# A change to a kernel

A Trainium2 kernel in Tile. Each change is traced through the code before it is run; then its result is given, and at the end why.

## The inputs

The reference program's inputs, by name, type and shape:

~~~text
L0_attn_hidden_states: float32 [8, 256, 256]
L0_attn_Wq: float32 [2048, 256]
L0_attn_Wk: float32 [2048, 256]
L0_attn_Wv: float32 [4096, 256]
L0_attn_Wo: float32 [256, 4096]
L0_attn_Wq_conv: float32 [2048, 128, 4]
L0_attn_bq_conv: float32 [2048]
L0_attn_Wk_conv: float32 [2048, 128, 4]
L0_attn_bk_conv: float32 [2048]
L0_attn_Wg: float32 [16, 256]
L0_attn_bg: float32 [16]
L0_attn_Wb: float32 [16, 256]
L0_attn_bb: float32 [16]
L0_ffn_gate_w: float32 [256, 7]
L0_ffn_expert_bias: float32 [7]
L0_ffn_shared_w1: float32 [1, 256, 256]
L0_ffn_shared_w2: float32 [1, 128, 256]
L0_ffn_routed_w1: float32 [7, 256, 256]
L0_ffn_routed_w2: float32 [7, 128, 256]
L1_attn_w_qkv: float32 [768, 256]
L1_attn_w_swiglu: float32 [2048, 256]
L1_attn_w_out: float32 [256, 1024]
L1_ffn_gate_w: float32 [8, 256]
L1_ffn_w1: float32 [8, 176, 256]
L1_ffn_w2: float32 [8, 176, 256]
L1_ffn_w3: float32 [8, 256, 176]
L1_ffn_sw1: float32 [352, 256]
L1_ffn_sw2: float32 [352, 256]
L1_ffn_sw3: float32 [256, 352]
L2_attn_wq: float32 [256, 256]
L2_attn_bq: float32 [256]
L2_attn_wk: float32 [256, 256]
L2_attn_bk: float32 [256]
L2_attn_wv: float32 [256, 256]
L2_attn_bv: float32 [256]
L2_attn_wo: float32 [256, 256]
L2_attn_bo: float32 [256]
L2_ffn_Wsh_up: float32 [2, 256, 128]
L2_ffn_Wsh_down: float32 [2, 128, 256]
L2_ffn_Wrt_up: float32 [16, 256, 128]
L2_ffn_Wrt_down: float32 [16, 128, 256]
L2_ffn_W_router: float32 [256, 16]
L3_attn_Wq: float32 [16, 256]
L3_attn_Wk: float32 [16, 256]
L3_attn_Wog: float32 [256, 256]
L3_attn_Wig: float32 [256, 256]
L3_attn_g_weight: float32 [256]
L3_ffn_W_router: float32 [8, 256]
L3_ffn_W_sgate: float32 [1, 256]
L3_ffn_Ws_gate_up: float32 [256, 1408]
L3_ffn_Ws_down: float32 [704, 256]
L3_ffn_We_gate_up: float32 [8, 256, 352]
L3_ffn_We_down: float32 [8, 176, 256]
~~~

## The kernel

This version passes the check below. Parts that the changes do not touch are left out, as marked.

~~~python
from contextlib import ExitStack
import numpy as np
import concourse.bass as bass
import concourse.tile as tile
from concourse import mybir
from concourse._compat import with_exitstack
F32 = mybir.dt.float32
I32 = mybir.dt.int32
AF = mybir.ActivationFunctionType
ALU = mybir.AluOpType
AX = mybir.AxisListType
PSUM = bass.MemoryType.PSUM
DRAM = bass.MemoryType.DRAM
P = 128
B, S, D = 8, 256, 256
T = B * S
NT = T // P
NB = T // 512
KD2 = D // P
CAP = T // 7
NEG = -1.0e30
def _constants():
    c = {}
    i = np.arange(P)
    eye = np.eye(P, dtype=np.float32)
    c["ident"] = eye
    c["triu"] = (i[:, None] <= i[None, :]).astype(np.float32)
    c["ones"] = np.ones((P, P), np.float32)
    c["maskneg"] = np.where(i[None, :] <= i[:, None], 0.0, NEG).astype(np.float32)
    c["blk"] = ((i[:, None] <= i[None, :]) & (i[:, None] // 32 == i[None, :] // 32)).astype(np.float32)
    z = np.zeros((P, P), np.float32)
    c["dinit"] = np.concatenate([eye, z, eye, eye, z, eye], 1)
    first = (np.arange(2 * S) % 32 == 0).astype(np.float32)
    c["first"] = np.broadcast_to(first, (P, 2 * S))
    c["later"] = np.broadcast_to(1.0 - first, (P, 2 * S))
    same = (i[:, None] // NT == i[None, :] // NT).astype(np.float32)
    c["same"] = same
    c["before"] = same * (i[:, None] < i[None, :])
    c["qmask"] = np.where((i[:, None] // 8) % 4 == np.arange(4)[None, :], 1.0 / np.sqrt(np.float32(8)), 0.0)
    for e in (7, 8, 16):
        c[f"prio{e}"] = np.broadcast_to(np.tile(e - np.arange(e), NT), (P, NT * e))
    at, n = {}, 0
    for k, v in c.items():
        at[k] = (n, n + v.shape[1])
        n += v.shape[1]
    return np.concatenate([np.asarray(v, np.float32) for v in c.values()], 1), at
_CONST, _AT = _constants()
def _kmaj(w):
    return np.ascontiguousarray(w.reshape(KD2, P, -1).transpose(1, 0, 2))
def _up(mats, rows):
    out = np.zeros((P, rows // P, len(mats), KD2, P), np.float32)
    for m, w in enumerate(mats):
        full = np.zeros((D, rows), np.float32)
        full[:, : w.shape[1]] = w
        out[:, :, m] = full.reshape(KD2, P, rows // P, P).transpose(1, 2, 0, 3)
    return out
def _down(w, rows):
    full = np.zeros((rows, D), np.float32)
    full[: w.shape[0]] = w
    return np.ascontiguousarray(full.reshape(rows // P, P, D).transpose(1, 0, 2))
def _cols(w, n):
    return np.ascontiguousarray(w.reshape(n, P).T)
def _layout(i):
    g = {k: np.asarray(v) for k, v in i.items()}
    a = {"x": g["L0_attn_hidden_states"].reshape(T, D), "const": _CONST}
    cat = np.concatenate
    up = cat([g["L0_ffn_routed_w1"], g["L0_ffn_shared_w1"]], 0)
    a["f0_up"] = _up(
        [up[:, :, 128:].transpose(1, 0, 2).reshape(D, 1024), up[:, :, :128].transpose(1, 0, 2).reshape(D, 1024)], 1024
    )
    a["f0_dn"] = _down(cat([g["L0_ffn_routed_w2"], g["L0_ffn_shared_w2"]], 0).reshape(1024, D), 1024)
    a["f0_r"] = _kmaj(g["L0_ffn_gate_w"])
    a["f0_b"] = g["L0_ffn_expert_bias"].reshape(1, 7)
    hk = 16
    for n in "qk":
        a[f"a0_{n}"] = np.ascontiguousarray(g[f"L0_attn_W{n}"].reshape(hk, P, KD2, P).transpose(0, 3, 2, 1))
        a[f"a0_c{n}"] = np.ascontiguousarray(g[f"L0_attn_W{n}_conv"].reshape(hk, P, P, 4).transpose(0, 2, 3, 1))
        a[f"a0_b{n}"] = _cols(g[f"L0_attn_b{n}_conv"], hk)
    a["a0_v"] = np.ascontiguousarray(g["L0_attn_Wv"].reshape(hk, 256, KD2, P).transpose(0, 3, 2, 1))
    a["a0_o"] = np.ascontiguousarray(g["L0_attn_Wo"].reshape(D, hk, 2, P).transpose(1, 3, 2, 0))
    a["a0_gb"] = _kmaj(cat([g["L0_attn_Wb"], g["L0_attn_Wg"]], 0).T)
    a["a0_bgb"] = cat([g["L0_attn_bb"], g["L0_attn_bg"]]).reshape(32, 1)
    def rows(w):
        return w.reshape(-1, w.shape[-1]).T
    a["f1_up"] = _up(
        [cat([rows(g["L1_ffn_w1"]), g["L1_ffn_sw1"].T], 1), cat([rows(g["L1_ffn_w2"]), g["L1_ffn_sw2"].T], 1)], 1792
    )
    a["f1_dn"] = _down(cat([g["L1_ffn_w3"].transpose(0, 2, 1).reshape(-1, D), g["L1_ffn_sw3"].T], 0), 1792)
    a["f1_r"] = _kmaj(g["L1_ffn_gate_w"].T)
    a["a1_qkv"] = _kmaj(g["L1_attn_w_qkv"].T)
    sw = g["L1_attn_w_swiglu"]
    a["a1_up"] = _up([sw[1024:].T, sw[:1024].T], 1024)
    a["a1_dn"] = _down(g["L1_attn_w_out"].T, 1024)
    a["f2_up"] = _up([cat([g["L2_ffn_Wrt_up"], g["L2_ffn_Wsh_up"]], 0).transpose(1, 0, 2).reshape(D, 2304)], 2304)
    a["f2_dn"] = _down(cat([g["L2_ffn_Wrt_down"], g["L2_ffn_Wsh_down"]], 0).reshape(2304, D), 2304)
    a["f2_r"] = _kmaj(g["L2_ffn_W_router"])
    for n in "qkvo":
        a[f"a2_{n}"] = _kmaj(g[f"L2_attn_w{n}"].T)
    for n in "qk":
        a[f"a2_b{n}"] = _cols(g[f"L2_attn_b{n}"], 2)
    for n in "vo":
        a[f"a2_b{n}"] = g[f"L2_attn_b{n}"].reshape(1, D)
    ge, gs = g["L3_ffn_We_gate_up"], g["L3_ffn_Ws_gate_up"]
    def both(lo_e, hi_e, lo_s, hi_s):
        return cat([ge[:, :, lo_e:hi_e].transpose(1, 0, 2).reshape(D, -1), gs[:, lo_s:hi_s]], 1)
    a["f3_up"] = _up([both(0, 176, 0, 704), both(176, 352, 704, 1408)], 2176)
    a["f3_dn"] = _down(cat([g["L3_ffn_We_down"].reshape(-1, D), g["L3_ffn_Ws_down"]], 0), 2176)
    a["f3_r"] = _kmaj(cat([g["L3_ffn_W_router"], g["L3_ffn_W_sgate"]], 0).T)
    for n in "qk":
        w = np.zeros((D, 32), np.float32)
        w[:, :16] = g[f"L3_attn_W{n}"].T
        a[f"a3_{n}"] = _kmaj(w)
    a["a3_og"] = _kmaj(g["L3_attn_Wog"].T)
    a["a3_ig"] = _kmaj(g["L3_attn_Wig"].T)
    a["a3_g"] = g["L3_attn_g_weight"].reshape(1, D)
    return {k: np.ascontiguousarray(v) for k, v in a.items()}
class Net:
    def __init__(self, ctx, tc, io):
        self.tc, self.nc, self.io = tc, tc.nc, io
        nc = self.nc
        self.const = ctx.enter_context(tc.tile_pool(name="const", bufs=1))
        self.flow = ctx.enter_context(tc.tile_pool(name="flow", bufs=1))
        self.small = ctx.enter_context(tc.tile_pool(name="small", bufs=2))
        self.dram = ctx.enter_context(tc.tile_pool(name="dram", bufs=2, space=DRAM))
        self.psum = None
        self.x = []
        for i in range(NT):
            t = self.flow.tile([P, D], F32, tag=f"x{i}", name=f"x{i}")
            nc.sync.dma_start(t, io["x"][i * P : (i + 1) * P, :])
            self.x.append(t)
        self.c = {}
        for k in ("ident", "prio7", "prio8", "prio16"):
            self.c[k] = self.constant(self.const, k)
    def constant(self, pool, name):
        lo, hi = _AT[name]
        t = pool.tile([P, hi - lo], F32, tag=f"c_{name}", name=f"c_{name}", bufs=1)
        self.nc.sync.dma_start(t, self.io["const"][:, lo:hi])
        return t
    def load(self, pool, name, parts=1):
        src = self.io[name]
        t = pool.tile(list(src.shape), F32, tag=name, name=name, bufs=1)
        n = src.shape[1]
        step = -(-n // parts)
        for lo in range(0, n, step):
            hi = min(n, lo + step)
            self.nc.sync.dma_start(t[:, lo:hi], src[:, lo:hi])
        return t
    def row(self, pool, name):
        src = self.io[name]
        t = pool.tile([P, src.shape[1]], F32, tag=name, name=name, bufs=1)
        self.nc.sync.dma_start(t, src[0, :].partition_broadcast(P))
        return t
    def bank(self, tag, bufs=2):
        return self.psum.tile([P, 512], F32, tag=tag, name=tag, bufs=bufs)
    def rstd(self, out, var, scale, eps):
        nc = self.nc
        nc.vector.tensor_scalar(out, var, scale, eps, ALU.mult, ALU.add)
        nc.scalar.activation(out, out, AF.Sqrt)
        nc.vector.reciprocal(out, out)
    def to_columns(self, tiles, j):
        nc = self.nc
        hT = self.flow.tile([P, KD2, 512], F32, tag=f"hT{j}", name=f"hT{j}")
        for k in range(KD2):
            ps = self.bank("t")
            for q in range(4):
                nc.tensor.transpose(ps[:, q * P : (q + 1) * P], tiles[q][:, k * P : (k + 1) * P], self.c["ident"])
            (nc.vector.tensor_copy if k == 0 else nc.scalar.copy)(hT[:, k, :], ps)
        return hT
    def normed(self, keep=None):
        nc = self.nc
        out = []
        for j in range(NB):
            mv = self.small.tile([P, 4, 2], F32, tag="mv", name="mv")
            for q in range(4):
                st = self.small.tile([P, 6], F32, tag="st", name="st")
                nc.vector.bn_stats(st, self.x[4 * j + q])
                nc.vector.bn_aggr(mv[:, q, :], st)
            rs = self.small.tile([P, 4], F32, tag="rs", name="rs")
            self.rstd(rs, mv[:, :, 1], 1.0, 1e-5)
            tiles = []
            for q in range(4):
                if keep is None:
                    h = self.small.tile([P, D], F32, tag="h", name="h", bufs=5)
                else:
                    h = keep.tile([P, D], F32, tag=f"h{4 * j + q}", name=f"h{4 * j + q}")
                nc.vector.tensor_scalar(h, self.x[4 * j + q], mv[:, q, 0:1], rs[:, q : q + 1], ALU.subtract, ALU.mult)
                tiles.append(h)
            if keep is None:
                out.append(self.to_columns(tiles, j))
            else:
                out.append(tiles)
        return out
    def logits(self, pool, hT, wr):
        nc = self.nc
        n = wr.shape[2]
        ps = self.bank("t")
        for i in range(NT):
            for k in range(KD2):
                nc.tensor.matmul(
                    ps[:, i * n : (i + 1) * n],
                    lhsT=hT[i // 4][:, k, (i % 4) * P : (i % 4 + 1) * P],
                    rhs=wr[:, k, :],
                    start=(k == 0),
                    stop=(k == KD2 - 1),
                )
        lg = pool.tile([P, NT, n], F32, tag="lg", name="lg")
        nc.vector.tensor_copy(lg, ps[:, : NT * n].rearrange("p (i e) -> p i e", e=n))
        return lg
    def softmax(self, pool, lg, e):
        nc = self.nc
        m = pool.tile([P, NT], F32, tag="r_m", name="r_m")
        nc.vector.tensor_reduce(m, lg, AX.X, ALU.max)
        p = pool.tile([P, NT, e], F32, tag="r_p", name="r_p")
        nc.vector.tensor_tensor(p, lg, m.unsqueeze(2).to_broadcast([P, NT, e]), ALU.subtract)
        nc.scalar.activation(p, p, AF.Exp)
        s = pool.tile([P, NT], F32, tag="r_s", name="r_s")
        nc.vector.tensor_reduce(s, p, AX.X, ALU.add)
        nc.vector.reciprocal(s, s)
        nc.vector.tensor_tensor(p, p, s.unsqueeze(2).to_broadcast([P, NT, e]), ALU.mult)
        return p
    def top2(self, pool, p, e, out):
        nc = self.nc
        prio = self.c[f"prio{e}"].rearrange("p (i e) -> p i e", e=e)
        full = [P, NT, e]
        sel = []
        cur = p
        for n in range(2):
            m = pool.tile([P, NT], F32, tag="r_m", name="r_m")
            nc.vector.tensor_reduce(m, cur, AX.X, ALU.max)
            eq = pool.tile(full, F32, tag=f"r_eq{n}", name=f"r_eq{n}")
            nc.vector.tensor_tensor(eq, cur, m.unsqueeze(2).to_broadcast(full), ALU.is_equal)
            nc.vector.tensor_tensor(eq, eq, prio, ALU.mult)
            nc.vector.tensor_reduce(m, eq, AX.X, ALU.max)
            nc.vector.tensor_tensor(eq, eq, m.unsqueeze(2).to_broadcast(full), ALU.is_equal)
            sel.append(eq)
            if n == 0:
                cur = pool.tile(full, F32, tag="r_cur", name="r_cur")
                nc.vector.scalar_tensor_tensor(cur, eq, -2.0, p, ALU.mult, ALU.add)
        nc.vector.tensor_tensor(sel[0], sel[0], sel[1], ALU.add)
        nc.vector.tensor_tensor(out.rearrange("p e i -> p i e"), sel[0], p, ALU.mult)
    def rows_of(self, pool, w, n):
        nc = self.nc
        out = []
        for lo in range(0, n * NT, P):
            r = min(P, n * NT - lo)
            ps = self.bank("t")
            nc.tensor.transpose(ps[:r, :P], w[:, lo : lo + r], self.c["ident"])
            t = pool.tile([P, P], F32, tag="r_rows", name="r_rows")
            nc.vector.tensor_copy(t[:r, :], ps[:r, :P])
            out.append((lo, r, t))
        return out
    def by_token(self, rows, n):
        d = self.dram.tile([n * NT, P], F32, tag="wt", name="wt")
        for lo, r, t in rows:
            self.nc.sync.dma_start(d[lo : lo + r, :], t[:r, :])
        return d.rearrange("(e i) t -> e (i t)", i=NT)
    def glu(self, pool, hT, up, dn, func, weights=None, scale=1.0):
        for j in range(NB):
            self.glu_block(pool, hT[j], j, up, dn, func, weights, scale)
    def glu_block(self, pool, hT, j, up, dn, func, weights, scale):
        nc = self.nc
        nch, nm = up.shape[1], up.shape[2]
        mids = []
        for c in range(nch):
            ps = []
            for m in range(nm):
                t = self.bank("up", 4)
                for k in range(KD2):
                    nc.tensor.matmul(t, lhsT=up[:, c, m, k, :], rhs=hT[:, k, :], start=(k == 0), stop=(k == KD2 - 1))
                ps.append(t)
            mid = pool.tile([P, 512], F32, tag="mid", name="mid", bufs=nch + 4)
            ws = weights(c) if weights else []
            if nm == 1:
                nc.scalar.activation(mid, ps[0], func)
            else:
                act = pool.tile([P, 512], F32, tag="act", name="act", bufs=3)
                nc.scalar.activation(act, ps[0], func)
                nc.vector.tensor_tensor(mid, act, ps[1], ALU.mult)
            if ws:
                wb = pool.tile([P, 512], F32, tag="wb", name="wb", bufs=4)
                for lo, hi, row in ws:
                    nc.sync.dma_start(wb[lo:hi, :], row[j * 512 : (j + 1) * 512].partition_broadcast(hi - lo))
                nc.gpsimd.tensor_tensor(mid, mid, wb, ALU.mult)
            mids.append(mid)
        for q in range(4):
            i = 4 * j + q
            y = self.bank("y")
            for c in range(nch):
                nc.tensor.matmul(
                    y[:, :D], lhsT=mids[c][:, q * P : (q + 1) * P], rhs=dn[:, c, :], start=(c == 0), stop=(c == nch - 1)
                )
            nc.vector.scalar_tensor_tensor(self.x[i], y[:, :D], scale, self.x[i], ALU.mult, ALU.add)
def _moe_rows(d, e, width, shared=None):
    def of(c):
        out, lo = [], 0
        while lo < P:
            n = (c * P + lo) // width
            if n >= e:
                if shared is not None:
                    out.append((lo, P, shared))
                break
            hi = min(P, (n + 1) * width - c * P)
            out.append((lo, hi, d[n, :]))
            lo = hi
        return out
    return of
def ffn0(net, w):
    nc, tc = net.nc, net.tc
    with tc.tile_pool(name="f0", bufs=2, reuse_waits="tile") as pool:
        hT = net.normed()
        E, R = 7, 7 * NT
        lg = net.logits(pool, hT, w["f0_r"])
        nc.vector.tensor_tensor(lg, lg, w["f0_b"].unsqueeze(1).to_broadcast([P, NT, E]), ALU.add)
        aff = pool.tile([P, NT, E], F32, tag="aff", name="aff")
        nc.scalar.activation(aff, lg, AF.Sigmoid)
        score = pool.tile([P, E, NT], F32, tag="score", name="score")
        net.top2(pool, aff, E, score)
        sc = net.rows_of(pool, score.rearrange("p e i -> p (e i)"), E)[0][2][:R, :]
        thr = pool.tile([R, 1], F32, tag="thr", name="thr", bufs=1)
        cand = pool.tile([R, 1], F32, tag="cand", name="cand", bufs=1)
        junk = pool.tile([R, P], F32, tag="junk", name="junk", bufs=1)
        nc.vector.memset(thr, 0.0)
        def total(cnt, m):
            ps = net.bank("t")
            nc.tensor.matmul(ps[:R, 0:1], lhsT=w[m][:R, :R], rhs=cnt, start=True, stop=True)
            return ps[:R, 0:1]
        for bit in range(29, -1, -1):
            nc.vector.tensor_scalar(cand.bitcast(I32), thr.bitcast(I32), 1 << bit, None, ALU.bitwise_or)
            cnt = pool.tile([R, 1], F32, tag="cnt", name="cnt")
            nc.vector.tensor_scalar(junk, sc, cand[:, 0:1], None, ALU.is_ge, ALU.add, accum_out=cnt)
            hit = pool.tile([R, 1], F32, tag="hit", name="hit")
            nc.vector.scalar_tensor_tensor(hit, total(cnt, "same"), CAP - 0.5, cand, ALU.is_ge, ALU.mult)
            nc.vector.tensor_tensor(thr, thr, hit, ALU.max)
        above = pool.tile([R, P], F32, tag="above", name="above", bufs=1)
        equal = pool.tile([R, P], F32, tag="equal", name="equal", bufs=1)
        n_above = pool.tile([R, 1], F32, tag="n_above", name="n_above", bufs=1)
        n_equal = pool.tile([R, 1], F32, tag="n_equal", name="n_equal", bufs=1)
        nc.vector.tensor_scalar(above, sc, thr[:, 0:1], None, ALU.is_gt, ALU.add, accum_out=n_above)
        nc.vector.tensor_scalar(equal, sc, thr[:, 0:1], None, ALU.is_equal, ALU.add, accum_out=n_equal)
        room = pool.tile([R, 1], F32, tag="room", name="room", bufs=1)
        nc.vector.tensor_scalar(room, total(n_above, "same"), -1.0, float(CAP), ALU.mult, ALU.add)
        before = pool.tile([R, 1], F32, tag="before_n", name="before_n", bufs=1)
        nc.vector.tensor_copy(before, total(n_equal, "before"))
        rank = pool.tile([R, P], F32, tag="rank", name="rank", bufs=1)
# ... lines 345 to 348 left out
        wt = pool.tile([R, P], F32, tag="wt_sb", name="wt_sb", bufs=1)
# ... lines 350 to 352 left out
def attn0(net):
    nc, tc = net.nc, net.tc
    HK = 16
    with tc.tile_pool(name="a0", bufs=2, reuse_waits="tile") as pool:
        hT = net.normed()
# ... lines 358 to 361 left out
        gb = pool.tile([32, T], F32, tag="gb", name="gb", bufs=1)
# ... lines 363 to 367 left out
        gd = net.dram.tile([32, T], F32, tag="gd", name="gd")
        nc.sync.dma_start(gd, gb)
        dec = pool.tile([HK, B, 384], F32, tag="dec", name="dec", bufs=1)
# ... lines 371 to 375 left out
        dd = net.dram.tile([HK, B * 384], F32, tag="dd", name="dd")
        nc.sync.dma_start(dd, dec.rearrange("p b t -> p (b t)"))
        pads = []
        for n in range(4):
            t = pool.tile([P, 2, 259], F32, tag=f"pad{n}", name=f"pad{n}", bufs=1)
            nc.gpsimd.memset(t, 0.0)
            pads.append(t)
        for h in range(HK):
            ws = {}
            for n in ("q", "k", "cq", "ck", "v", "o"):
                src = net.io[f"a0_{n}"]
                t = pool.tile(list(src.shape[1:]), F32, tag=f"w{n}", name=f"w{n}")
                nc.sync.dma_start(t, src[h])
                ws[n] = t
            for j in range(NB):
                dbc = pool.tile([P, 768], F32, tag="dbc", name="dbc")
                nc.sync.dma_start(dbc, dd[h, j * 768 : (j + 1) * 768].partition_broadcast(P))
                gbc = pool.tile([P, 512], F32, tag="gbc", name="gbc")
                nc.sync.dma_start(gbc, gd[HK + h, j * 512 : (j + 1) * 512].partition_broadcast(P))
                decay = pool.tile([P, 768], F32, tag="decay", name="decay")
                nc.vector.tensor_tensor_scan(decay, dbc, dinit, 0.0, ALU.mult, ALU.add)
                cols = {}
                for n in "qk":
# ... lines 399 to 414 left out
                    t = pool.tile([P, 512], F32, tag=f"{n}T", name=f"{n}T")
                    nc.scalar.activation(t, pc, AF.Silu, bias=bias[n][:, h : h + 1])
                    cols[n] = t
                v = pool.tile([P, 4, 256], F32, tag="v", name="v")
# ... lines 419 to 431 left out
                for b in range(2):
# ... lines 433 to 441 left out
                    att = pool.tile([P, 384], F32, tag="att", name="att", bufs=3)
# ... lines 443 to 452 left out
                    oT = pool.tile([P, 2, 256], F32, tag="oT", name="oT", bufs=3)
# ... lines 454 to 456 left out
                    for u in range(2):
                        i = 4 * j + 2 * b + u
                        y = net.bank("y")
                        for vb in range(2):
# ... lines 461 to 466 left out
                            )
                        nc.vector.tensor_tensor(net.x[i], y[:, :D], net.x[i], ALU.add)
def ffn1(net, w):
    with net.tc.tile_pool(name="f1", bufs=2, reuse_waits="tile") as pool:
        hT = net.normed()
        E = 8
        lg = net.logits(pool, hT, w["f1_r"])
        p = net.softmax(pool, lg, E)
        comb = pool.tile([P, E, NT], F32, tag="comb", name="comb")
        net.top2(pool, p, E, comb)
        d = net.by_token(net.rows_of(pool, comb.rearrange("p e i -> p (e i)"), E), E)
        net.glu(pool, hT, w["f1_up"], w["f1_dn"], AF.Silu, _moe_rows(d, E, 176), 0.5)
def attn1(net):
    nc, tc = net.nc, net.tc
    EPS = 1.1920929e-07
    with tc.tile_pool(name="a1", bufs=2, reuse_waits="tile") as pool:
        wqkv = net.load(pool, "a1_qkv", parts=2)
        up = net.load(pool, "a1_up", parts=4)
        dn = net.load(pool, "a1_dn", parts=2)
        triu = net.constant(pool, "triu")
        ones = net.constant(pool, "ones")
        with tc.tile_pool(name="a1k", bufs=1, reuse_waits="tile") as keep:
            rows = net.normed(keep)
            qkv, rr = [], []
            for j in range(NB):
                ss = pool.tile([P, 4], F32, tag="ss", name="ss")
                scaled = []
                for q in range(4):
                    h, x = rows[j][q], net.x[4 * j + q]
                    nc.gpsimd.tensor_tensor(x, x, h, ALU.add)
                    junk = pool.tile([P, D], F32, tag="junk", name="junk")
                    nc.scalar.activation(junk, h, AF.Square, accum_out=ss[:, q : q + 1])
                net.rstd(ss, ss, 1.0 / D, EPS)
                for q in range(4):
                    h = pool.tile([P, D], F32, tag="hr", name="hr", bufs=5)
# ... lines 502 to 504 left out
                r = keep.tile([P, 8], F32, tag=f"r{j}", name=f"r{j}")
                for q in range(4):
                    t = keep.tile([P, 768], F32, tag=f"qkv{4 * j + q}", name=f"qkv{4 * j + q}")
# ... lines 508 to 518 left out
                    for n in range(2):
                        junk = pool.tile([P, D], F32, tag="junk", name="junk")
# ... lines 521 to 528 left out
            for j in range(NB):
                outs = []
                last = None
                for q in range(4):
                    i = 4 * j + q
                    t, r = qkv[i], rr[j]
                    w = pool.tile([P, 2, D], F32, tag="w", name="w", bufs=3)
                    nc.scalar.activation(w[:, 1, :], t[:, D : 2 * D], AF.Exp, scale=r[:, 4 + q : 5 + q])
                    eq = pool.tile([P, D], F32, tag="eq", name="eq")
# ... lines 538 to 548 left out
                    y = pool.tile([P, D], F32, tag="yv", name="yv", bufs=5)
                    nc.vector.tensor_tensor(y, cum[:, :D], eq, ALU.mult)
                    outs.append(y)
                yT.append(net.to_columns(outs, j))
        with tc.tile_pool(name="a1g", bufs=2, reuse_waits="tile") as mids:
            net.glu(mids, yT, up, dn, AF.Silu)
def ffn2(net, w):
    with net.tc.tile_pool(name="f2", bufs=2, reuse_waits="tile") as pool:
        hT = net.normed()
        E = 16
        lg = net.logits(pool, hT, w["f2_r"])
        p = net.softmax(pool, lg, E)
        comb = pool.tile([P, E, NT], F32, tag="comb", name="comb")
        net.top2(pool, p, E, comb)
        d = net.by_token(net.rows_of(pool, comb.rearrange("p e i -> p (e i)"), E), E)
        net.glu(pool, hT, w["f2_up"], w["f2_dn"], AF.Gelu, _moe_rows(d, E, P), 0.5)
def attn2(net):
    nc, tc = net.nc, net.tc
    NH, HD = 32, 8
    with tc.tile_pool(name="a2", bufs=2, reuse_waits="tile") as pool:
        hT = net.normed()
        wt = {n: net.load(pool, f"a2_{n}") for n in "qkvo"}
# ... lines 571 to 574 left out
        for j in range(NB):
            qx = pool.tile([P, 2, 4, 512], F32, tag="qx", name="qx")
            kT = pool.tile([P, 2, 512], F32, tag="kT", name="kT")
# ... lines 578 to 594 left out
            v = pool.tile([P, 4, D], F32, tag="v", name="v")
# ... lines 596 to 606 left out
            def scores(b, u, c, r, sums):
# ... lines 608 to 610 left out
                ps = net.psum.tile([P, 4, 256], F32, tag="sc", name="sc", bufs=2)
# ... lines 612 to 621 left out
                mx = pool.tile([P, 4], F32, tag="mx", name="mx", bufs=3)
                nc.vector.tensor_reduce(mx, ps[:, :, :ns], AX.X, ALU.max, negate=True)
                pt = pool.tile([P, 4, 256], F32, tag="pt", name="pt", bufs=3)
# ... lines 625 to 633 left out
            def values(b, u, c, r, pt, po):
                h0 = 16 * c + 4 * r
                pT = []
                for sb in range(u + 1):
                    tp = net.bank("t")
                    for n in range(4):
                        nc.tensor.transpose(
                            tp[:, n * P : (n + 1) * P], pt[:, n, sb * P : (sb + 1) * P], net.c["ident"]
                        )
                    t = pool.tile([P, 512], F32, tag="pT", name="pT", bufs=4)
                    nc.vector.tensor_copy(t, tp)
                    pT.append(t)
                for n in range(4):
                    hs = slice((h0 + n) * HD, (h0 + n + 1) * HD)
                    for sb in range(u + 1):
                        nc.tensor.matmul(
                            po[:, hs],
                            lhsT=pT[sb][:, n * P : (n + 1) * P],
                            rhs=v[:, 2 * b + sb, hs],
                            start=(sb == 0),
                            stop=(sb == u),
                        )
            def finish(b, u, sums, po):
                i = 4 * j + 2 * b + u
                nc.vector.reciprocal(sums, sums)
                o = pool.tile([P, NH, HD], F32, tag="o", name="o")
                nc.vector.tensor_tensor(
                    o,
                    po[:, :D].rearrange("p (h d) -> p h d", d=HD),
                    sums.unsqueeze(2).to_broadcast([P, NH, HD]),
                    ALU.mult,
                )
                of = o.rearrange("p h d -> p (h d)")
                tp = net.bank("t")
                for k in range(KD2):
                    nc.tensor.transpose(tp[:, k * P : (k + 1) * P], of[:, k * P : (k + 1) * P], net.c["ident"])
                oT = pool.tile([P, 256], F32, tag="oT", name="oT")
                nc.scalar.copy(oT, tp[:, :256])
                y = net.bank("y")
                for k in range(KD2):
                    nc.tensor.matmul(
                        y[:, :D], lhsT=oT[:, k * P : (k + 1) * P], rhs=wt["o"][:, k, :], start=(k == 0), stop=(k == 1)
                    )
                nc.gpsimd.tensor_tensor(net.x[i], net.x[i], bo, ALU.add)
                nc.vector.tensor_tensor(net.x[i], y[:, :D], net.x[i], ALU.add)
            before = None
            for b in range(2):
                for u in range(2):
                    sums = pool.tile([P, NH], F32, tag="sums", name="sums")
                    po = net.bank("y")
                    for c in range(2):
                        for r in range(4):
                            pt = scores(b, u, c, r, sums)
                            if before:
                                values(*before[0])
                                if before[1]:
                                    finish(*before[1])
                            before = (b, u, c, r, pt, po), (b, u, sums, po) if c == 1 and r == 3 else None
            values(*before[0])
            finish(*before[1])
def ffn3(net, w):
    nc = net.nc
    with net.tc.tile_pool(name="f3", bufs=2, reuse_waits="tile") as pool:
        hT = net.normed()
        E = 8
        lg = net.logits(pool, hT, w["f3_r"])
        comb = pool.tile([P, E + 1, NT], F32, tag="comb", name="comb")
        nc.scalar.activation(comb[:, E, :], lg[:, :, E], AF.Sigmoid)
        p = net.softmax(pool, lg[:, :, :E], E)
        net.top2(pool, p, E, comb[:, :E, :])
        d = net.by_token(net.rows_of(pool, comb.rearrange("p e i -> p (e i)"), E + 1), E + 1)
        net.glu(pool, hT, w["f3_up"], w["f3_dn"], AF.Silu, _moe_rows(d, E, 176, d[E, :]), 0.5)
def attn3(net):
    nc, tc = net.nc, net.tc
    CH = 32
    NC = S // CH
    with (
        tc.tile_pool(name="a3", bufs=2, reuse_waits="tile") as pool,
        tc.tile_pool(name="a3k", bufs=1, reuse_waits="tile") as keep,
    ):
# ... lines 714 to 717 left out
        first, later = net.constant(keep, "first"), net.constant(keep, "later")
        rows = net.normed(keep)
        hT = [net.to_columns(rows[j], j) for j in range(NB)]
        full = [P, 2, S]
        q = keep.tile(full, F32, tag="q", name="q")
        k = keep.tile(full, F32, tag="k", name="k")
# ... lines 724 to 737 left out
        flat = "p g t -> p (g t)"
        a = keep.tile(full, F32, tag="a", name="a")
        nc.scalar.activation(a, k, AF.Sigmoid, scale=-1.0)
        a1 = keep.tile(full, F32, tag="a1", name="a1")
        nc.gpsimd.tensor_tensor(a1.rearrange(flat), a.rearrange(flat), first, ALU.mult)
        nc.vector.tensor_tensor(a.rearrange(flat), a.rearrange(flat), later, ALU.mult)
        pr = keep.tile(full, F32, tag="pr", name="pr")
# ... lines 745 to 760 left out
        for g in range(2):
            for u in range(2):
                ps = net.bank("t")
                nc.tensor.transpose(ps[:, :P], ku[:, g, u * P : (u + 1) * P], net.c["ident"])
                t = keep.tile([P, P], F32, tag=f"kuT{g}{u}", name=f"kuT{g}{u}")
                nc.vector.tensor_copy(t, ps[:, :P])
                kuT[g, u] = t
        def tile_of(b, u):
            return rows[b // 2][2 * (b % 2) + u]
        state = {}
        zero = keep.tile([P, D], F32, tag="zero", name="zero")
        nc.gpsimd.memset(zero, 0.0)
        for g in range(2):
            state[g, 0] = zero
            for c in range(NC - 1):
# ... lines 776 to 782 left out
                s = keep.tile([P, D], F32, tag=f"s{g}{c}", name=f"s{g}{c}")
# ... lines 784 to 789 left out
        o = keep.tile([P, NT, D], F32, tag="o", name="o")
        ss = keep.tile([P, NT], F32, tag="ss", name="ss")
        for b in range(B):
# ... lines 793 to 798 left out
            att = pool.tile([P, 2, P], F32, tag="att", name="att")
# ... lines 800 to 802 left out
            for u in range(2):
# ... lines 804 to 815 left out
                junk = pool.tile([P, D], F32, tag="junk", name="junk")
                nc.scalar.activation(junk, o[:, i, :], AF.Square, accum_out=ss[:, i : i + 1])
        net.rstd(ss, ss, 1.0 / D, 1e-5)
        for i in range(NT):
            tp = net.bank("t")
            for kk in range(KD2):
                nc.tensor.transpose(tp[:, kk * P : (kk + 1) * P], o[:, i, kk * P : (kk + 1) * P], net.c["ident"])
            oT = pool.tile([P, 256], F32, tag="oT", name="oT")
# ... lines 824 to 835 left out
            sg = pool.tile([P, D], F32, tag="sg", name="sg")
            nc.scalar.activation(sg, go[:, :D], AF.Silu)
            rm = pool.tile([P, D], F32, tag="rm", name="rm")
# ... lines 839 to 841 left out
FFNS, ATTNS = (ffn0, ffn1, ffn2, ffn3), (attn0, attn1, attn2, attn3)
@with_exitstack
def kernel_body(ctx: ExitStack, tc: tile.TileContext, io, out: bass.AP):
    nc = tc.nc
    net = Net(ctx, tc, io)
    for layer in range(4):
        with tc.tile_pool(name=f"l{layer}", bufs=1, reuse_waits="tile") as pool:
            n = f"f{layer}"
            w = {f"{n}_r": net.load(pool, f"{n}_r")}
            if layer == 0:
                w["f0_b"] = net.row(pool, "f0_b")
                w["same"] = net.constant(pool, "same")
                w["before"] = net.constant(pool, "before")
            w[f"{n}_up"] = net.load(pool, f"{n}_up", parts=4)
            w[f"{n}_dn"] = net.load(pool, f"{n}_dn", parts=2)
            for step in range(3):
                with tc.tile_pool(name="psum", bufs=2, space=PSUM, reuse_waits="tile") as net.psum:
                    if step == 1:
                        ATTNS[layer](net)
                    else:
                        FFNS[layer](net, w)
    for i in range(NT):
        nc.sync.dma_start(out[i * P : (i + 1) * P, :], net.x[i])
def kernel(**inputs):
# ... lines 866 to 870 left out
    for name, a in _layout(inputs).items():
        arrays[f"in_{name}_dram"] = a
        io[name] = nc.dram_tensor(f"in_{name}_dram", a.shape, mybir.dt.from_np(a.dtype), kind="ExternalInput").ap()
    out = nc.dram_tensor("out_0_dram", (T, D), F32, kind="ExternalOutput").ap()
# ... lines 875 to 879 left out
~~~

## The check

Each version is built for the chip and then run in the instruction-level simulator with its race detector on. The run must end, and the outputs must be finite and agree with the reference within bounds. A version can fail by a data race, a semaphore race, a deadlock, NaN or inf, wrong values, a read of memory that it has not written, or a refusal by the build. The simulator fills memory that was never written with NaN and refuses most reads of bytes that still belong to an earlier tile. Tile gives a tile its slot at its first write; tiles of one tag take their slots in the order in which the code first writes them, while other ready work may be reordered; a deadlock over slots is found when the kernel is built.

## Change 1, to the kernel above

~~~diff
--- before.py
+++ after.py
@@ -19,6 +19,7 @@
 KD2 = D // P
 CAP = T // 7
 NEG = -1.0e30
+TILES = {e: (2 * T + e * (P - 1)) // P for e in (8, 16)}
 def _constants():
     c = {}
     i = np.arange(P)
@@ -37,6 +38,11 @@
     c["same"] = same
     c["before"] = same * (i[:, None] < i[None, :])
     c["qmask"] = np.where((i[:, None] // 8) % 4 == np.arange(4)[None, :], 1.0 / np.sqrt(np.float32(8)), 0.0)
+    c["below"] = (i[:, None] < i[None, :]).astype(np.float32)
+    c["steps"] = np.broadcast_to(128.0 * np.arange(16), (P, 16))
+    for e in (8, 16):
+        c[f"keep{e}"] = np.broadcast_to(np.tile(np.arange(NT) > 0, e), (P, e * NT))
+        c[f"slot{e}"] = np.broadcast_to(np.repeat(np.arange(TILES[e]), e), (P, TILES[e] * e))
     for e in (7, 8, 16):
         c[f"prio{e}"] = np.broadcast_to(np.tile(e - np.arange(e), NT), (P, NT * e))
     at, n = {}, 0
@@ -58,6 +64,11 @@
     full = np.zeros((rows, D), np.float32)
     full[: w.shape[0]] = w
     return np.ascontiguousarray(full.reshape(rows // P, P, D).transpose(1, 0, 2))
+def _experts(mats):
+    w = np.concatenate(mats, 2)
+    return np.ascontiguousarray(w.reshape(w.shape[0], KD2, P, -1).transpose(2, 0, 1, 3))
+def _experts_down(w, n):
+    return np.ascontiguousarray(w.reshape(w.shape[0], n, -1, D).transpose(2, 0, 1, 3))
 def _cols(w, n):
     return np.ascontiguousarray(w.reshape(n, P).T)
 def _layout(i):
@@ -80,19 +91,19 @@
     a["a0_o"] = np.ascontiguousarray(g["L0_attn_Wo"].reshape(D, hk, 2, P).transpose(1, 3, 2, 0))
     a["a0_gb"] = _kmaj(cat([g["L0_attn_Wb"], g["L0_attn_Wg"]], 0).T)
     a["a0_bgb"] = cat([g["L0_attn_bb"], g["L0_attn_bg"]]).reshape(32, 1)
-    def rows(w):
-        return w.reshape(-1, w.shape[-1]).T
-    a["f1_up"] = _up(
-        [cat([rows(g["L1_ffn_w1"]), g["L1_ffn_sw1"].T], 1), cat([rows(g["L1_ffn_w2"]), g["L1_ffn_sw2"].T], 1)], 1792
-    )
-    a["f1_dn"] = _down(cat([g["L1_ffn_w3"].transpose(0, 2, 1).reshape(-1, D), g["L1_ffn_sw3"].T], 0), 1792)
+    a["f1_eup"] = _experts([g["L1_ffn_w1"].transpose(0, 2, 1), g["L1_ffn_w2"].transpose(0, 2, 1)])
+    a["f1_edn"] = _experts_down(g["L1_ffn_w3"].transpose(0, 2, 1), 2)
+    a["f1_up"] = _up([g["L1_ffn_sw1"].T, g["L1_ffn_sw2"].T], 384)
+    a["f1_dn"] = _down(g["L1_ffn_sw3"].T, 384)
     a["f1_r"] = _kmaj(g["L1_ffn_gate_w"].T)
     a["a1_qkv"] = _kmaj(g["L1_attn_w_qkv"].T)
     sw = g["L1_attn_w_swiglu"]
     a["a1_up"] = _up([sw[1024:].T, sw[:1024].T], 1024)
     a["a1_dn"] = _down(g["L1_attn_w_out"].T, 1024)
-    a["f2_up"] = _up([cat([g["L2_ffn_Wrt_up"], g["L2_ffn_Wsh_up"]], 0).transpose(1, 0, 2).reshape(D, 2304)], 2304)
-    a["f2_dn"] = _down(cat([g["L2_ffn_Wrt_down"], g["L2_ffn_Wsh_down"]], 0).reshape(2304, D), 2304)
+    a["f2_eup"] = _experts([g["L2_ffn_Wrt_up"]])
+    a["f2_edn"] = _experts_down(g["L2_ffn_Wrt_down"], 1)
+    a["f2_up"] = _up([g["L2_ffn_Wsh_up"].transpose(1, 0, 2).reshape(D, 256)], 256)
+    a["f2_dn"] = _down(g["L2_ffn_Wsh_down"].reshape(256, D), 256)
     a["f2_r"] = _kmaj(g["L2_ffn_W_router"])
     for n in "qkvo":
         a[f"a2_{n}"] = _kmaj(g[f"L2_attn_w{n}"].T)
@@ -101,10 +112,10 @@
     for n in "vo":
         a[f"a2_b{n}"] = g[f"L2_attn_b{n}"].reshape(1, D)
     ge, gs = g["L3_ffn_We_gate_up"], g["L3_ffn_Ws_gate_up"]
-    def both(lo_e, hi_e, lo_s, hi_s):
-        return cat([ge[:, :, lo_e:hi_e].transpose(1, 0, 2).reshape(D, -1), gs[:, lo_s:hi_s]], 1)
-    a["f3_up"] = _up([both(0, 176, 0, 704), both(176, 352, 704, 1408)], 2176)
-    a["f3_dn"] = _down(cat([g["L3_ffn_We_down"].reshape(-1, D), g["L3_ffn_Ws_down"]], 0), 2176)
+    a["f3_eup"] = _experts([ge])
+    a["f3_edn"] = _experts_down(g["L3_ffn_We_down"], 2)
+    a["f3_up"] = _up([gs[:, :704], gs[:, 704:]], 768)
+    a["f3_dn"] = _down(g["L3_ffn_Ws_down"], 768)
     a["f3_r"] = _kmaj(cat([g["L3_ffn_W_router"], g["L3_ffn_W_sgate"]], 0).T)
     for n in "qk":
         w = np.zeros((D, 32), np.float32)
@@ -123,6 +134,7 @@
         self.small = ctx.enter_context(tc.tile_pool(name="small", bufs=2))
         self.dram = ctx.enter_context(tc.tile_pool(name="dram", bufs=2, space=DRAM))
         self.psum = None
+        self.uid = 0
         self.x = []
         for i in range(NT):
             t = self.flow.tile([P, D], F32, tag=f"x{i}", name=f"x{i}")
@@ -254,10 +266,186 @@
         for lo, r, t in rows:
             self.nc.sync.dma_start(d[lo : lo + r, :], t[:r, :])
         return d.rearrange("(e i) t -> e (i t)", i=NT)
+    def route(self, pool, lg, e, const):
+        nc = self.nc
+        full = [P, NT, e]
+        n = TILES[e]
+        p = self.softmax(pool, lg, e)
+        prio = self.c[f"prio{e}"].rearrange("p (i e) -> p i e", e=e)
+        wt = pool.tile([P, 2, NT], F32, tag="r_wt", name="r_wt", bufs=1)
+        sel = pool.tile([P, 2, NT, e], F32, tag="r_sel", name="r_sel", bufs=1)
+        m = pool.tile([P, NT], F32, tag="r_m", name="r_m")
+        cur = p
+        for k in range(2):
+            eq = sel[:, k]
+            nc.vector.tensor_reduce(wt[:, k, :], cur, AX.X, ALU.max)
+            nc.vector.tensor_tensor(eq, cur, wt[:, k, :].unsqueeze(2).to_broadcast(full), ALU.is_equal)
+            nc.vector.tensor_tensor(eq, eq, prio, ALU.mult)
+            nc.vector.tensor_reduce(m, eq, AX.X, ALU.max)
+            nc.vector.tensor_tensor(eq, eq, m.unsqueeze(2).to_broadcast(full), ALU.is_equal)
+            if k == 0:
+                cur = pool.tile(full, F32, tag="r_cur", name="r_cur", bufs=1)
+                nc.vector.scalar_tensor_tensor(cur, eq, -2.0, p, ALU.mult, ALU.add)
+        both = pool.tile(full, F32, tag="r_both", name="r_both", bufs=1)
+        nc.vector.tensor_tensor(both, sel[:, 0], sel[:, 1], ALU.add)
+        flat = both.rearrange("p i e -> p (i e)")
+        total, before = self.bank("t"), self.bank("t")
+        nc.tensor.matmul(total[:, : NT * e], lhsT=const["ones"], rhs=flat, start=True, stop=True)
+        nc.tensor.matmul(before[:, : NT * e], lhsT=const["below"], rhs=flat, start=True, stop=True)
+        by_e = total[:, : NT * e].rearrange("p (i e) -> p e i", e=e)
+        cnt = pool.tile([P, e], F32, tag="r_cnt", name="r_cnt", bufs=1)
+        nc.vector.tensor_reduce(cnt, by_e, AX.X, ALU.add)
+        over = pool.tile([P, e, 16], F32, tag="r_over", name="r_over", bufs=1)
+        nc.vector.tensor_tensor(
+            over, cnt.unsqueeze(2).to_broadcast([P, e, 16]), const["steps"].unsqueeze(1).to_broadcast([P, e, 16]), ALU.is_gt
+        )
+        tiles = pool.tile([P, e], F32, tag="r_tiles", name="r_tiles", bufs=1)
+        nc.vector.tensor_reduce(tiles, over, AX.X, ALU.add)
+        end = pool.tile([P, e], F32, tag="r_end", name="r_end", bufs=1)
+        nc.vector.tensor_tensor_scan(end, const["ones"][:, :e], tiles, 0.0, ALU.mult, ALU.add)
+        add = pool.tile([P, e, NT], F32, tag="r_add", name="r_add", bufs=1)
+        nc.vector.tensor_copy(add[:, :, 1:], by_e[:, :, : NT - 1])
+        nc.vector.tensor_tensor(add[:, :, 0], end, tiles, ALU.subtract)
+        nc.vector.tensor_scalar(add[:, :, 0], add[:, :, 0], float(P), None, ALU.mult)
+        at = pool.tile([P, e, NT], F32, tag="r_at", name="r_at", bufs=1)
+        nc.vector.tensor_tensor_scan(
+            at.rearrange("p e i -> p (e i)"), const[f"keep{e}"], add.rearrange("p e i -> p (e i)"), 0.0, ALU.mult, ALU.add
+        )
+        pos = pool.tile(full, F32, tag="r_pos", name="r_pos", bufs=1)
+        nc.vector.tensor_tensor(
+            pos, at.rearrange("p e i -> p i e"), before[:, : NT * e].rearrange("p (i e) -> p i e", e=e), ALU.add
+        )
+        nc.vector.tensor_tensor(sel, sel, pos.unsqueeze(1).to_broadcast([P, 2, NT, e]), ALU.mult)
+        slot_f = pool.tile([P, 2, NT], F32, tag="r_slot_f", name="r_slot_f", bufs=1)
+        nc.vector.tensor_reduce(slot_f, sel, AX.X, ALU.add)
+        slot = pool.tile([P, 2, NT], I32, tag="r_slot", name="r_slot", bufs=1)
+        nc.vector.tensor_copy(slot, slot_f)
+        past = pool.tile([1, n, e], F32, tag="r_past", name="r_past", bufs=1)
+        nc.vector.tensor_tensor(
+            past,
+            end[0:1].unsqueeze(1).to_broadcast([1, n, e]),
+            const[f"slot{e}"][0:1].rearrange("p (s e) -> p s e", e=e),
+            ALU.is_le,
+        )
+        which_f = pool.tile([1, n], F32, tag="r_which_f", name="r_which_f", bufs=1)
+        nc.vector.tensor_reduce(which_f, past, AX.X, ALU.add)
+        nc.vector.tensor_scalar(which_f, which_f, float(e - 1), None, ALU.min)
+        which = pool.tile([1, n], I32, tag="r_which", name="r_which", bufs=1)
+        nc.vector.tensor_copy(which, which_f)
+        nc.vector.tensor_scalar(wt, wt, 0.5, None, ALU.mult)
+        return slot, wt, which
+    def experts(self, pool, rows, hT, lg, e, w, n, width, func, const, shared):
+        nc, tc = self.nc, self.tc
+        slot, wt, which = self.route(pool, lg, e, const)
+        up, dn = w[f"{n}_eup"], w[f"{n}_edn"]
+        two = up.shape[3] == 2 * width
+        parts, r = dn.shape[2], dn.shape[0]
+        nt = TILES[e]
+        sent = self.dram.tile([nt * P, D], F32, tag="sent", name="sent", bufs=1)
+        back = self.dram.tile([nt * P, D], F32, tag="back", name="back", bufs=1)
+        group = f"{n}{self.uid}"
+        self.uid += 1
+        for i in range(NT):
+            for k in range(2):
+                ins = nc.gpsimd.indirect_dma_start(
+                    out=sent,
+                    out_offset=bass.IndirectOffsetOnAxis(ap=slot[:, k, i : i + 1], axis=0),
+                    in_=rows[i],
+                    in_offset=None,
+                )
+                tc.declare_no_dep(ins.ins, group=group, reason="distinct slots")
+                tc.add_to_no_dep_group(group, ins.ins)
+        for j in range(NB):
+            shared(j)
+        G = 4
+        got, hs, mids, acts, whiches = {}, {}, {}, {}, {}
+        def fetch(s):
+            if s % G == 0:
+                q = min(G, nt - s)
+                t = pool.tile([P, G, D], F32, tag="got", name="got", bufs=3)
+                nc.sync.dma_start(t[:, :q, :], sent[s * P : (s + q) * P, :].rearrange("(q p) d -> p q d", p=P))
+                for u in range(q):
+                    got[s + u] = t[:, u, :]
+        def turn(s):
+            ps = self.bank("t")
+            for k in range(KD2):
+                nc.tensor.transpose(ps[:, k * P : (k + 1) * P], got[s][:, k * P : (k + 1) * P], self.c["ident"])
+            t = pool.tile([P, KD2, P], F32, tag="hs", name="hs", bufs=3)
+            nc.vector.tensor_copy(t, ps[:, : KD2 * P].rearrange("p (k t) -> p k t", k=KD2))
+            hs[s] = t
+        def expert_of(s):
+            if s % 8 == 0:
+                q = min(8, nt - s)
+                _, values = nc.values_load_multi_w_load_instructions(
+                    which[0:1, s : s + q],
+                    engines=[mybir.EngineType.PE],
+                    min_val=0,
+                    max_val=e - 1,
+                    skip_runtime_bounds_check_because="a count of experts, at most e - 1",
+                )
+                for u in range(q):
+                    whiches[s + u] = values[u]
+            return whiches[s]
+        def first(s):
+            x = expert_of(s)
+            ps = self.bank("up", 4)
+            ncol = up.shape[3]
+            for k in range(KD2):
+                nc.tensor.matmul(
+                    ps[:, :ncol], lhsT=hs[s][:, k, :], rhs=up[:, bass.ds(x, 1), k, :], start=(k == 0), stop=(k == KD2 - 1)
+                )
+            mid = pool.tile([P, width], F32, tag="emid", name="emid", bufs=3)
+            if two:
+                act = pool.tile([P, width], F32, tag="eact", name="eact", bufs=3)
+                nc.scalar.activation(act, ps[:, :width], func)
+                nc.vector.tensor_tensor(mid, act, ps[:, width:ncol], ALU.mult)
+            else:
+                nc.scalar.activation(mid, ps[:, :width], func)
+            mids[s] = mid
+        def flip(s):
+            ps = self.bank("t")
+            for c in range(parts):
+                nc.tensor.transpose(ps[:r, c * P : (c + 1) * P], mids[s][:, c * r : (c + 1) * r], self.c["ident"])
+            t = pool.tile([r, parts, P], F32, tag="midT", name="midT", bufs=3)
+            nc.scalar.copy(t, ps[:r, : parts * P].rearrange("p (c t) -> p c t", c=parts))
+            acts[s] = t
+        def second(s):
+            x = whiches[s]
+            y = self.bank("y")
+            for c in range(parts):
+                nc.tensor.matmul(
+                    y[:, :D], lhsT=acts[s][:, c, :], rhs=dn[:, bass.ds(x, 1), c, :], start=(c == 0), stop=(c == parts - 1)
+                )
+            t = pool.tile([P, D], F32, tag="res", name="res", bufs=4)
+            nc.vector.tensor_copy(t, y[:, :D])
+            nc.sync.dma_start(back[s * P : (s + 1) * P, :], t)
+        for s in range(nt + 3):
+            if s == 0:
+                fetch(0)
+            if s + 4 < nt:
+                fetch(s + 4)
+            if s < nt:
+                turn(s)
+            if 0 <= s - 1 < nt:
+                first(s - 1)
+            if 0 <= s - 2 < nt:
+                flip(s - 2)
+            if 0 <= s - 3 < nt:
+                second(s - 3)
+        for i in range(NT):
+            for k in range(2):
+                t = pool.tile([P, D], F32, tag="mine", name="mine", bufs=6)
+                nc.gpsimd.indirect_dma_start(
+                    out=t,
+                    out_offset=None,
+                    in_=back,
+                    in_offset=bass.IndirectOffsetOnAxis(ap=slot[:, k, i : i + 1], axis=0),
+                )
+                nc.vector.scalar_tensor_tensor(self.x[i], t, wt[:, k, i : i + 1], self.x[i], ALU.mult, ALU.add)
     def glu(self, pool, hT, up, dn, func, weights=None, scale=1.0):
         for j in range(NB):
             self.glu_block(pool, hT[j], j, up, dn, func, weights, scale)
-    def glu_block(self, pool, hT, j, up, dn, func, weights, scale):
+    def glu_block(self, pool, hT, j, up, dn, func, weights, scale, gate=None):
         nc = self.nc
         nch, nm = up.shape[1], up.shape[2]
         mids = []
@@ -289,7 +477,8 @@
                 nc.tensor.matmul(
                     y[:, :D], lhsT=mids[c][:, q * P : (q + 1) * P], rhs=dn[:, c, :], start=(c == 0), stop=(c == nch - 1)
                 )
-            nc.vector.scalar_tensor_tensor(self.x[i], y[:, :D], scale, self.x[i], ALU.mult, ALU.add)
+            by = scale if gate is None else gate[:, i : i + 1]
+            nc.vector.scalar_tensor_tensor(self.x[i], y[:, :D], by, self.x[i], ALU.mult, ALU.add)
 def _moe_rows(d, e, width, shared=None):
     def of(c):
         out, lo = [], 0
@@ -466,16 +655,26 @@
                                 stop=(vb == 1),
                             )
                         nc.vector.tensor_tensor(net.x[i], y[:, :D], net.x[i], ALU.add)
+def sparse(net, w, n, e, width, func, gated=False):
+    nc = net.nc
+    with (
+        net.tc.tile_pool(name=n, bufs=2, reuse_waits="tile") as pool,
+        net.tc.tile_pool(name=f"{n}k", bufs=1, reuse_waits="tile") as keep,
+    ):
+        const = {k: net.constant(keep, k) for k in ("ones", "below", "steps", f"keep{e}", f"slot{e}")}
+        rows = net.normed(keep)
+        hT = [net.to_columns(rows[j], j) for j in range(NB)]
+        lg = net.logits(pool, hT, w[f"{n}_r"])
+        gate = None
+        if gated:
+            gate = keep.tile([P, NT], F32, tag="sgate", name="sgate")
+            nc.scalar.activation(gate, lg[:, :, e], AF.Sigmoid)
+            nc.vector.tensor_scalar(gate, gate, 0.5, None, ALU.mult)
+        def shared(j):
+            net.glu_block(pool, hT[j], j, w[f"{n}_up"], w[f"{n}_dn"], func, None, 0.5, gate)
+        net.experts(pool, [t for r in rows for t in r], hT, lg[:, :, :e], e, w, n, width, func, const, shared)
 def ffn1(net, w):
-    with net.tc.tile_pool(name="f1", bufs=2, reuse_waits="tile") as pool:
-        hT = net.normed()
-        E = 8
-        lg = net.logits(pool, hT, w["f1_r"])
-        p = net.softmax(pool, lg, E)
-        comb = pool.tile([P, E, NT], F32, tag="comb", name="comb")
-        net.top2(pool, p, E, comb)
-        d = net.by_token(net.rows_of(pool, comb.rearrange("p e i -> p (e i)"), E), E)
-        net.glu(pool, hT, w["f1_up"], w["f1_dn"], AF.Silu, _moe_rows(d, E, 176), 0.5)
+    sparse(net, w, "f1", 8, 176, AF.Silu)
 def attn1(net):
     nc, tc = net.nc, net.tc
     EPS = 1.1920929e-07
@@ -553,15 +752,7 @@
         with tc.tile_pool(name="a1g", bufs=2, reuse_waits="tile") as mids:
             net.glu(mids, yT, up, dn, AF.Silu)
 def ffn2(net, w):
-    with net.tc.tile_pool(name="f2", bufs=2, reuse_waits="tile") as pool:
-        hT = net.normed()
-        E = 16
-        lg = net.logits(pool, hT, w["f2_r"])
-        p = net.softmax(pool, lg, E)
-        comb = pool.tile([P, E, NT], F32, tag="comb", name="comb")
-        net.top2(pool, p, E, comb)
-        d = net.by_token(net.rows_of(pool, comb.rearrange("p e i -> p (e i)"), E), E)
-        net.glu(pool, hT, w["f2_up"], w["f2_dn"], AF.Gelu, _moe_rows(d, E, P), 0.5)
+    sparse(net, w, "f2", 16, P, AF.Gelu)
 def attn2(net):
     nc, tc = net.nc, net.tc
     NH, HD = 32, 8
@@ -692,17 +883,7 @@
             values(*before[0])
             finish(*before[1])
 def ffn3(net, w):
-    nc = net.nc
-    with net.tc.tile_pool(name="f3", bufs=2, reuse_waits="tile") as pool:
-        hT = net.normed()
-        E = 8
-        lg = net.logits(pool, hT, w["f3_r"])
-        comb = pool.tile([P, E + 1, NT], F32, tag="comb", name="comb")
-        nc.scalar.activation(comb[:, E, :], lg[:, :, E], AF.Sigmoid)
-        p = net.softmax(pool, lg[:, :, :E], E)
-        net.top2(pool, p, E, comb[:, :E, :])
-        d = net.by_token(net.rows_of(pool, comb.rearrange("p e i -> p (e i)"), E + 1), E + 1)
-        net.glu(pool, hT, w["f3_up"], w["f3_dn"], AF.Silu, _moe_rows(d, E, 176, d[E, :]), 0.5)
+    sparse(net, w, "f3", 8, 176, AF.Silu, gated=True)
 def attn3(net):
     nc, tc = net.nc, net.tc
     CH = 32
@@ -854,6 +1035,9 @@
                 w["before"] = net.constant(pool, "before")
             w[f"{n}_up"] = net.load(pool, f"{n}_up", parts=4)
             w[f"{n}_dn"] = net.load(pool, f"{n}_dn", parts=2)
+            if layer:
+                w[f"{n}_eup"] = net.load(pool, f"{n}_eup", parts=4)
+                w[f"{n}_edn"] = net.load(pool, f"{n}_edn", parts=2)
             for step in range(3):
                 with tc.tile_pool(name="psum", bufs=2, space=PSUM, reuse_waits="tile") as net.psum:
                     if step == 1:
~~~

### Trace

1. The hunks, in order.
 - `TILES` becomes 39 for 8 experts ((4096+1016)//128) and 47 for 16 ((4096+2032)//128).
 - Constants `below`, `steps`, `keep8/16` and `slot8/16` are added.
 - `_experts` and `_experts_down` repack routed weights; `f1/f2/f3_up` and `_dn` keep only the shared part.
 - `Net.uid` is added; `route` and `experts` are new, with tags `r_*`, `got`, `hs`, `emid`, `eact`, `midT`, `res`, `mine`, DRAM tags `sent` and `back`, and PSUM tags `t`, `up`, `y`.
 - `glu_block` takes `gate`.
 - `sparse` replaces the bodies of `ffn1`, `ffn2`, `ffn3`.
 - The layer loop loads `_eup` and `_edn` when `layer` is nonzero.

2. Weight shapes. For f1, `_experts` joins two (8,256,176) arrays to (8,256,352) and gives [128,8,2,352]; `two` holds, since 352 = 2*176. `_experts_down` gives [88,8,2,256], so `r` is 88 and `parts` 2. For f2 the shapes are [128,16,2,128] and [128,16,1,256]; `two` is false. For f3 the array is already 352 wide, activated half first, as `both(0, 176, ...)` was. The shared f1 part has 3 chunks, f2 has 2, f3 has 6, zero padded by `_up` and `_down`. The layouts agree with their uses.

3. Are the new names written before use? `sparse` fetches `ones`, `below`, `steps`, `keep{e}`, `slot{e}` with `constant`, and all are keys of `c`. `w[f"{n}_eup"]` is set by `if layer:`, and only layers 1 to 3 call `sparse`. These reads have writers.

4. Routing arithmetic. `wt[:, k, :]` takes the maximum; `prio` breaks ties; the second trip uses `cur` with the winner lowered by 2. `total` is the per-block count over all partitions, and `before` sums `below[p,t]`, which is tokens with p < t. In `add`, column 0 is 128*(end - tiles) and column i is the count of block i-1; `keep{e}` is 0 at i = 0, so the scan restarts for each expert. With 300 tokens for expert 0, `over` is 1 for steps 0, 128, 256, so `tiles` is 3 and expert 1 starts at slot 384. Slots are distinct, and the largest needed tile count is at most 39 or 47. Each token has two slots, so 4096 slots are assigned.

5. Is any operand illegal? `pos` adds SBUF `at` and PSUM `before`, with only one PSUM input, which the Trainium skill's PSUM page allows for VectorE. The same holds for `mid` from `act` and `ps[:, width:ncol]`, and for the result from `y` and `self.x[i]`. `ps[:, :ncol]` is 352 or 128 fp32, inside one 2 KiB bank. Scatters and gathers come from `nc.gpsimd` and touch SBUF and DRAM only. `gate[:, i : i + 1]` is a [P,1] scalar. PSUM tags are `t` 2, `up` 4, `y` 2, a total of 8 banks.

6. Is space close? The largest new weights are 22,528 + 16,384 bytes per partition in f1 and f3, `rows` in `keep` are 16 KiB, `got` 12 KiB, and f3's `mid` 10 slots of 2 KiB; the removed dense weights were larger than the shared remainder. The sum is likely within the limit.

7. Does `declare_no_dep` drop a needed order? The scatters are grouped by `group = f"{n}{self.uid}"`, a new name per call, and name only each other. Their slots are distinct by step 4. The fetch `nc.sync.dma_start(t[:, :q, :], sent[...])` is not in the group, so nothing printed removes its dependency on the scatters.

8. Pipeline slots. At s = 0 `fetch(0)` and `fetch(4)` run; at s = 4 `fetch(8)`; `got` has 3 slots of 4 tiles, and the slot of tiles 0 to 3 is next taken by `fetch(12)` at s = 8, after `turn(3)`. `hs` lives one trip, with 3 slots; `emid` and `midT` likewise. At the last trips for nt = 39, `fetch(36)` at s = 32 has q = 3, and `second(38)` runs at s = 41. `whiches` is reloaded at s = 0, 8, 16, 24, 32, while `second` reads values from earlier groups still held. How the builder keeps those registers is not shown. No cycle of slots appears.

9. Who writes `sent`? Only `nc.gpsimd.indirect_dma_start(out=sent, ...)`, 16 blocks * 2 choices * 128 rows = 4096 rows. Its shape is `[nt * P, D]`: 4992 rows for 39 tiles, 6016 for 47. Thus 896 rows, or 1920, have no writer whatever the routing. No memset or fill of `sent` stands between its allocation and the fetches.

10. Are those rows read? `fetch` covers every s from 0 to nt - 1, with `sent[s * P : (s + q) * P, :]`, all 39 tiles, no test on counts. With 300 tokens for expert 0, rows 300 to 383 belong to tile 2, which the first fetch reads with s = 0..3. Trailing tiles past the last expert's end are read also. In layer 1's first FFN these bytes were never written by `sent`.

11. Could the padding be harmless? If a transpose only moves data, a bad row stays in its own column of `hs`, then its own row of `mid` and `res`, and the final gather reads assigned slots only. If it multiplies, `out = in.T @ identity` puts NaN times 0 into every column of the tile, so real tokens are lost. Either way, the read itself is of memory the kernel has not written. The check names such a read as a failure. The suspicion stays open as a fault.

12. `back` is different: `second` writes all nt * P rows for s = 0..nt-1, and the gather `in_=back` follows on tracked tiles. No row is missing there.

13. Weighing. Routing, shapes, PSUM and slots hold on the printed lines. The one certain fault, on every schedule and every input, is the fetch of unwritten padding rows of `sent` in layer 1's first FFN. It should show as a read of never-written memory; its nearest rival is the same NaN being reported on the way (E). The register loads and no-dependency calls rest on a builder not shown and rank below it. The forecast is a failure by G.

Verdict before the run: it reads memory that it has not written, or goes out of bounds (chance of passing: 8 in 100).

### Result

The version produced NaN or inf.

~~~text
NonfiniteError: sent_8095 has 7424 nan elements, 5.6640625%
~~~

## Trying a fix

Steps 9 and 10 found this. 7424 elements at 5.6640625% make a read of 131072, one `[P, G, D]` fetch from `sent_8095`; 7424 / 256 is 29 padding rows. Each row of `sent` needs a finite value before the scatters; `back` is written whole.

~~~diff
--- before.py
+++ after.py
@@ -344,4 +344,8 @@
         sent = self.dram.tile([nt * P, D], F32, tag="sent", name="sent", bufs=1)
         back = self.dram.tile([nt * P, D], F32, tag="back", name="back", bufs=1)
+        blank = pool.tile([P, D], F32, tag="blank", name="blank", bufs=1)
+        nc.vector.memset(blank, 0.0)
+        for s in range(nt):
+            nc.sync.dma_start(sent[s * P : (s + 1) * P, :], blank)
         group = f"{n}{self.uid}"
         self.uid += 1
~~~

The 39 or 47 fills cover every row of `sent`, so padding reads as zero and its results are never gathered. The fills are outside the no-dependency group, so the scatters should wait for them. `blank` costs 1 KiB per partition. The risk is that the grouped scatters after the first lose their edge to the fills, or that a fault in the register loads or the gathers, so far hidden, shows next. Chance of passing: 80 in 100.

The patched version passed the check.

The pass confirms that filling `sent` before the scatters removes the NaN and that no other fault the check looks for was hidden; the patched version was not run on a chip. This is a cure: every padding row now has a writer. It adds 39 or 47 fills to each call of `experts`, repeated in every sparse FFN. The pass does not show which ordering keeps the later grouped scatters behind the fills.

## Why change 1 failed

The rule comes from the check: the simulator fills memory that was never written with NaN, so a whole-tile load is sound only if each of its rows has a writer. Before the change the dense pass had no padded slots: `by_token` wrote every row of its DRAM tile before `glu_block` read it.

What a chip would hold in the padding rows is not shown. Finite bytes would be harmless as long as the results computed from them stay finite. The Trainium skill's TensorE page gives the transpose as a MATMUL, `out = in.T @ identity`, by which a NaN pattern could spoil real tokens; that was not run.

The trace in hindsight. The cause was reached. Steps 9 and 10 decided it, and their row counts recount correctly.

Step 13 expected "a read of never-written memory", while the check reported the NaN itself, which that step had named as the nearest rival.

Step 11 left open whether a transpose spreads NaN; the result does not settle it, since the message names `sent` itself. Step 13 left the no-dependency calls and the register loads to an unseen builder, as step 8 had done for the held registers. The patched version keeps both and passes in the simulator, which settles neither for a chip. Step 6 formed no full space total.

To carry over. When a scatter into padded, tile-aligned slots replaces a dense pass, compare the rows written with the rows that later whole-tile loads read, and find who first writes the padding.
